# Re-timing of the projection, rotary and scratch-write stages ahead of and inside the attention score loop, with a new PSUM bank assignment

A Trainium2 kernel in raw Bass, reviewed for correctness before it was run.

## The reference

~~~python
import numpy as np
import jax
import jax.numpy as jnp
def _softmax(x, axis=-1):
    return jax.nn.softmax(x, axis=axis)
def _gelu(x):
    return jax.nn.gelu(x, approximate=True)
def _silu(x):
    return jax.nn.silu(x)
def _sigmoid(x):
    return jax.nn.sigmoid(x)
def _layernorm(x, axis=-1, eps=1e-05):
    m = jnp.mean(x, axis=axis, keepdims=True)
    v = jnp.var(x, axis=axis, keepdims=True)
    return (x - m) / jnp.sqrt(v + eps)
def _scatter_add(tgt, idx, src, axis=0):
    return tgt.at[idx].add(src)
def _segment_sum(src, seg, n):
    return jax.ops.segment_sum(src, seg, n)
kernel_name = 'mk_sandwich_d1_jaxref_r8_2ba04a'
def setup_inputs(seed: int=0):
    np.random.seed(seed)
    _w = jnp.asarray
    def _L0_attn_setup():
        import jax, jax.numpy as jnp
        import numpy as np
        DIM = 512
        N_HEADS = 32
        N_KV_HEADS = 8
        HEAD_DIM = DIM // N_HEADS
        N_REP = N_HEADS // N_KV_HEADS
        THETA = 10000.0
        B, S = (4, 128)
        def _rope_cos_sin(seq_len):
            freqs = 1.0 / THETA ** (jnp.arange(0, HEAD_DIM, 2, dtype=jnp.float32) / HEAD_DIM)
            t = jnp.arange(seq_len, dtype=jnp.float32)
            ang = jnp.outer(t, freqs)
            return (jnp.cos(ang), jnp.sin(ang))
        def _apply_rope(x, cos, sin):
            xr = x[..., 0::2]
            xi = x[..., 1::2]
            c = cos[None, :, None, :]
            s = sin[None, :, None, :]
            out_r = xr * c - xi * s
            out_i = xr * s + xi * c
            return jnp.stack([out_r, out_i], axis=-1).reshape(x.shape)
        key = jax.random.key(seed)
        ks = jax.random.split(key, 5)
        sc = 1.0 / np.sqrt(DIM).astype(np.float32)
        x = jax.random.normal(ks[0], (B, S, DIM), jnp.float32)
        wq = jax.random.normal(ks[1], (DIM, N_HEADS * HEAD_DIM), jnp.float32) * sc
        wk = jax.random.normal(ks[2], (DIM, N_KV_HEADS * HEAD_DIM), jnp.float32) * sc
        wv = jax.random.normal(ks[3], (DIM, N_KV_HEADS * HEAD_DIM), jnp.float32) * sc
        wo = jax.random.normal(ks[4], (N_HEADS * HEAD_DIM, DIM), jnp.float32) * sc
        return {'x': x, 'wq': wq, 'wk': wk, 'wv': wv, 'wo': wo}
    _L0_attn_in = _L0_attn_setup()
    def _L0_ffn_setup():
        import jax, jax.numpy as jnp
        import numpy as np
        BATCH, TOK, DIM, OUT = (4, 256, 512, 512)
        E, R, TOP_K = (8, 16, 2)
        SCALING = 16.0 / R
        key = jax.random.key(seed)
        ks = jax.random.split(key, 6)
        return {'x': jax.random.normal(ks[0], (BATCH, TOK, DIM), dtype=jnp.float32), 'W_base': jax.random.normal(ks[1], (OUT, DIM), dtype=jnp.float32) / np.sqrt(DIM), 'b_base': jax.random.normal(ks[2], (OUT,), dtype=jnp.float32) * 0.01, 'W_gate': jax.random.normal(ks[3], (E, DIM), dtype=jnp.float32) * 0.01, 'A': jax.random.normal(ks[4], (E, R, DIM), dtype=jnp.float32) / np.sqrt(DIM), 'B': jax.random.normal(ks[5], (OUT, OUT // OUT * R * 0 + R), dtype=jnp.float32)[None].repeat(E, 0) * 0.0 + jax.random.normal(ks[5], (E, OUT, R), dtype=jnp.float32) * 0.02}
    _L0_ffn_in = _L0_ffn_setup()
    _d = {'L0_attn_x': _L0_attn_in['x'], 'L0_attn_wq': _L0_attn_in['wq'], 'L0_attn_wk': _L0_attn_in['wk'], 'L0_attn_wv': _L0_attn_in['wv'], 'L0_attn_wo': _L0_attn_in['wo'], 'L0_ffn_W_base': _L0_ffn_in['W_base'], 'L0_ffn_b_base': _L0_ffn_in['b_base'], 'L0_ffn_W_gate': _L0_ffn_in['W_gate'], 'L0_ffn_A': _L0_ffn_in['A'], 'L0_ffn_B': _L0_ffn_in['B']}
    _x0 = _d['L0_attn_x']
    _d['L0_attn_x'] = jax.random.normal(jax.random.fold_in(jax.random.key(seed), 1), (4, 256, 512), dtype=_x0.dtype)
    del _x0
    return _d
def reference(L0_attn_x, L0_attn_wq, L0_attn_wk, L0_attn_wv, L0_attn_wo, L0_ffn_W_base, L0_ffn_b_base, L0_ffn_W_gate, L0_ffn_A, L0_ffn_B):
    def _L0_attn_ref(x, wq, wk, wv, wo):
        import jax, jax.numpy as jnp
        import numpy as np
        DIM = 512
        N_HEADS = 32
        N_KV_HEADS = 8
        HEAD_DIM = DIM // N_HEADS
        N_REP = N_HEADS // N_KV_HEADS
        THETA = 10000.0
        B, S = (4, 128)
        def _rope_cos_sin(seq_len):
            freqs = 1.0 / THETA ** (jnp.arange(0, HEAD_DIM, 2, dtype=jnp.float32) / HEAD_DIM)
            t = jnp.arange(seq_len, dtype=jnp.float32)
            ang = jnp.outer(t, freqs)
            return (jnp.cos(ang), jnp.sin(ang))
        def _apply_rope(x, cos, sin):
            xr = x[..., 0::2]
            xi = x[..., 1::2]
            c = cos[None, :, None, :]
            s = sin[None, :, None, :]
            out_r = xr * c - xi * s
            out_i = xr * s + xi * c
            return jnp.stack([out_r, out_i], axis=-1).reshape(x.shape)
        bsz, seq_len, _ = x.shape
        q = (x @ wq).reshape(bsz, seq_len, N_HEADS, HEAD_DIM)
        k = (x @ wk).reshape(bsz, seq_len, N_KV_HEADS, HEAD_DIM)
        v = (x @ wv).reshape(bsz, seq_len, N_KV_HEADS, HEAD_DIM)
        cos, sin = _rope_cos_sin(seq_len)
        q = _apply_rope(q, cos, sin)
        k = _apply_rope(k, cos, sin)
        k = jnp.repeat(k, N_REP, axis=2)
        v = jnp.repeat(v, N_REP, axis=2)
        scores = jnp.einsum('bqhd,bkhd->bhqk', q, k) / np.float32(np.sqrt(HEAD_DIM))
        mask = jnp.triu(jnp.full((seq_len, seq_len), -jnp.inf, dtype=scores.dtype), k=1)
        scores = scores + mask
        attn = jax.nn.softmax(scores.astype(jnp.float32), axis=-1).astype(q.dtype)
        out = jnp.einsum('bhqk,bkhd->bqhd', attn, v).reshape(bsz, seq_len, N_HEADS * HEAD_DIM)
        return out @ wo
    def _L0_ffn_ref(x, W_base, b_base, W_gate, A, B):
        import jax, jax.numpy as jnp
        import numpy as np
        BATCH, TOK, DIM, OUT = (4, 256, 512, 512)
        E, R, TOP_K = (8, 16, 2)
        SCALING = 16.0 / R
        result = jnp.einsum('bnd,od->bno', x, W_base) + b_base
        logits = jnp.einsum('bnd,ed->bne', x, W_gate)
        probs = jax.nn.softmax(logits.astype(jnp.float32), axis=-1)
        top_p, top_i = jax.lax.top_k(probs, TOP_K)
        top_p = top_p / jnp.sum(top_p, axis=-1, keepdims=True)
        top_p = top_p.astype(x.dtype)
        route_w = jnp.sum(jax.nn.one_hot(top_i, E, dtype=x.dtype) * top_p[..., None], axis=-2)
        h = jnp.einsum('bnd,erd->bner', x, A)
        hw = h * route_w[..., None]
        delta = jnp.einsum('bner,eor->bno', hw, B)
        return result + delta * SCALING
    x = L0_attn_x
    x = x + _layernorm(_L0_attn_ref(_layernorm(x, axis=-1), L0_attn_wq, L0_attn_wk, L0_attn_wv, L0_attn_wo), axis=-1)
    x = x + _layernorm(_L0_ffn_ref(_layernorm(x, axis=-1), L0_ffn_W_base, L0_ffn_b_base, L0_ffn_W_gate, L0_ffn_A, L0_ffn_B), axis=-1)
    return x
_drawn_inputs = setup_inputs
def setup_inputs(seed=0):
    import zlib
    import numpy as np
    out = dict(_drawn_inputs(seed))
    spreads = {}
    factors = {'L0_ffn_b_base': 8.0}
    for name, (base, spread) in spreads.items():
        noise = np.random.default_rng([zlib.crc32(name.encode()), seed]).standard_normal(out[name].shape)
        drawn = base * np.exp(spread * noise) if base else spread * noise
        out[name] = jnp.asarray(drawn.astype(out[name].dtype))
    for name, factor in factors.items():
        out[name] = (out[name] * factor).astype(out[name].dtype)
    return out
~~~

## The kernel before

This version passed the check below.

Parts that the change does not touch are left out, as marked.

~~~python
from contextlib import ExitStack
import numpy as np
import concourse.bass as bass
from concourse import mybir
F32 = mybir.dt.float32
F32R = mybir.dt.float32r
BF16 = mybir.dt.bfloat16
U32 = mybir.dt.uint32
ALU = mybir.AluOpType
ACT = mybir.ActivationFunctionType
AX = mybir.AxisListType
P = 128
BATCH, SEQ, DIM = 4, 256, 512
HEADS, KV_HEADS, HEAD_DIM = 32, 8, 16
REP = HEADS // KV_HEADS
FREQS = HEAD_DIM // 2
EXPERTS, RANK = 8, 16
EPS = 1e-5
TOKENS = BATCH * SEQ
TILES = TOKENS // P
KC = DIM // P
HALF = TOKENS // 2
GROUP_KV = 4
GROUP_HEADS = GROUP_KV * REP
GROUPS = BATCH * KV_HEADS // GROUP_KV
UNITS = BATCH * KV_HEADS
PARTS = 3
MAX_PARTS = 2
RUNS = ((0, 3), (3, 2), (5, 1))
TERMS = 6
SROWS = TERMS * HEAD_DIM
TROWS = SROWS + MAX_PARTS
RING = 5
PRING = 8
ST_LAG = 9
MAX_LAG = 6
PV_LAG = 14
STEPS = 4 * (GROUPS - 1) + PV_LAG + 3
DIVIDE = {28: 0, 36: 1}
ATTN_HIGH_0, ATTN_HIGH_1, ATTN_LOW = 30, 38, {32: 0, 39: 1}
MAX_STEP = {4 * gi + MAX_LAG - (gi == GROUPS - 1): gi for gi in range(GROUPS)}
LOADS = {7: 4, 15: 5, 18: 6, 22: 7}
VECTOR_OUT = 5
EARLY = {UNITS + ST_LAG - 1: 0, STEPS - 2: 1}
EARLY_OUT = {UNITS + 2: 0, UNITS + ST_LAG - 1: 1}
ROPE_3 = {0: 1, 1: 2}
MATMULS_4 = (1, 1, 1, 1, 1)
ROTATE_4, SPLIT_HIGH_4, SPLIT_MIDDLE_4, WRITE_4 = 5, 10, 12, 14
SPLIT_WEIGHTS = {15 + j: j for j in range(8)}
CAT = DIM + EXPERTS * RANK + EXPERTS
CATH = CAT // 2
YB = DIM - CATH
MASKED = -(2.0 ** 127)
def build(nc, x, wq, wk, wv, wo, wcat, lora_b, bias, tables, ident, maskq, iota, out):
    ctx = ExitStack()
    with ctx:
        place = {}
        def sb(name, shape, dt=F32):
            place[name] = nc.sbuf_base
            return ctx.enter_context(nc.sbuf_tensor(name, shape, dt))
        def over(name, shape, region, column):
            return nc.alloc_sbuf_tensor_at(name, shape, F32R, offset=place[region] + 4 * column)
        def sem(name):
            return ctx.enter_context(nc.semaphore(name))
        x_sb = sb("x_sb", [P, TILES, DIM])
        region_c = sb("region_c", [P, 7168])
        wq_sb = region_c[:, 0:2048].rearrange("p (c n) -> p c n", c=KC)
        wk_sb = region_c[:, 2048:2560].rearrange("p (c n) -> p c n", c=KC)
        wv_sb = region_c[:, 2560:3072].rearrange("p (c n) -> p c n", c=KC)
        tab_sb = region_c[:, 3072:4096].rearrange("p (a n) -> p a n", a=4)
        parts = region_c[:, 4096:7168].bitcast(BF16).rearrange("p (a i s n) -> p a i s n", a=2, i=2, s=PARTS)
        wo_h = over("wo_h", [P, REP, DIM], "region_c", 0)
        attn_h = over("attn_h", [P, 2, REP * SEQ], "region_c", 2048)
        wcat_h = over("wcat_h", [P, KC, CAT], "region_c", 4096)
        wo_sb = sb("wo_sb", [P, REP, DIM])
        wcat_sb = sb("wcat_sb", [P, KC, CAT])
        wo_l = over("wo_l", [P, REP, DIM], "wo_sb", 0)
        wcat_l = over("wcat_l", [P, KC, CAT], "wcat_sb", 0)
        lora_b_sb = sb("lora_b_sb", [P, DIM])
        bias_sb = sb("bias_sb", [P, DIM])
# ... lines 81 to 127 left out
        ps = ctx.enter_context(nc.psum_tensor("ps", [P, 8, 512], F32))
        q_scr = nc.dram_tensor("q_scr", [2, SROWS, GROUP_HEADS, TOKENS], BF16, kind="Internal").ap()
        k_scr = nc.dram_tensor("k_scr", [2, SROWS, KV_HEADS, HALF], BF16, kind="Internal").ap()
        r_scr = nc.dram_tensor("r_scr", [GROUPS, 64, 64], F32, kind="Internal").ap()
# ... lines 132 to 202 left out
        hwt_psum = sem("hwt_psum")
        hwt_ready = sem("hwt_ready")
        y_psum = sem("y_psum")
        y_ready = sem("y_ready")
        z2_ready = sem("z2_ready")
        out_ready = sem("out_ready")
        last_ready = sem("last_ready")
        out_stored = [sem(f"out_stored{i}") for i in range(2)]
        SETS = [(0, 0), "K", (0, 1), (1, 0), (1, 1)]
        SET_BANKS = [(2, 3), (4, 5), (6, 7), (2, 3), (4, 5)]
        set_of = {s: i for i, s in enumerate(SETS)}
        WRITES_Q = WRITES_K = 16 * 2 * len(RUNS)
        quarters = [(w[:, j, :], h[:, j, :], l[:, j, :]) for w, h, l in ((wo_sb, wo_h, wo_l), (wcat_sb, wcat_h, wcat_l))
                    for j in range(4)]
        def wait_o(engine, count):
            late = count - 2 * VECTOR_OUT
            engine.wait_ge(o_ready[late > 0], late if late > 0 else count)
        def copy_o(engine, copy, gi, qt):
            engine.wait_ge(o_psum, 2 * gi + qt + 1)
            if gi >= 2 and qt == 0:
                engine.wait_ge(den_loaded[(gi - 2) % 4], 64 * ((gi - 2) // 4 + 1))
                engine.wait_ge(num_loaded[(gi - 2) % 4], 64 * ((gi - 2) // 4 + 1))
            copy(o_sb[:, gi % 2, :, qt * P:(qt + 1) * P], ps[:, 6 + qt, :].rearrange("p (r n) -> p r n", r=REP))\
                .then_inc(o_ready[gi >= VECTOR_OUT], 1)
        block = ctx.enter_context(nc.Block())
        @block.sync
        def _(sp):
            sp.dma_start(x_sb[:, 0, :], x[0:P, :]).then_inc(x_loaded[0], 16)
            sp.dma_start(ident_sb[:, :], ident).then_inc(ident_loaded, 16)
            sp.dma_start(wv_sb[:, :, :], wv.rearrange("(c p) n -> p c n", p=P)).then_inc(wv_loaded, 16)
            wq_v = wq.rearrange("(c p) n -> p c n", p=P)
            for t in range(1, TILES):
                if t == 4:
                    sp.dma_start(wq_sb[:, :, 0:256], wq_v[:, :, 0:256]).then_inc(wq_loaded[0], 16)
                sp.dma_start(x_sb[:, t, :], x[t * P:(t + 1) * P, :]).then_inc(x_loaded[t], 16)
            sp.dma_start(tab_sb[:, :, :], tables).then_inc(tab_loaded, 16)
            sp.dma_start(wk_sb[:, :, :], wk.rearrange("(c p) n -> p c n", p=P)).then_inc(wk_loaded, 16)
            sp.dma_start(wq_sb[:, :, 256:512], wq_v[:, :, 256:512]).then_inc(wq_loaded[1], 16)
            sp.dma_start(mask_f[:, :], maskq).then_inc(mask_loaded, 16)
            sp.dma_start(wo_sb[:, :, :], wo.rearrange("(r p) n -> p r n", p=P)).then_inc(late_loaded, 16)
            sp.dma_start(wcat_sb[:, :, :], wcat.rearrange("(c p) n -> p c n", p=P)).then_inc(late_loaded, 16)
            sp.dma_start(lora_b_sb[:, :], lora_b).then_inc(late_loaded, 16)
            sp.dma_start(bias_sb[:, :], bias.partition_broadcast(P)).then_inc(late_loaded, 16)
            sp.dma_start(iota_sb[:, :], iota).then_inc(late_loaded, 16)
            def write_q(i):
                half, g = SETS[i]
                dst = q_scr[g].rearrange("(s i f) h n -> i (f h) s n", s=TERMS, i=2)
                for ri in range(2):
                    if i == 4:
                        sp.wait_ge(late_low, ri + 1)
                    else:
                        sp.wait_ge(part_l[ri], i + 1)
                    sp.wait_ge(part_m, 2 * i + 1 + ri)
                    for first, count in RUNS:
                        sp.dma_start(dst[ri, :, first:first + count, half * HALF:(half + 1) * HALF],
                                     parts[:, i % 2, ri, 0:count, :]).then_inc(scr_written[i], 16)
            def write_k(part, half):
                i = set_of["K"]
                first, count = RUNS[part]
                dst = k_scr[half].rearrange("(s i f) h n -> i (f h) s n", s=TERMS, i=2)
                for ri in range(2):
                    if part == 0:
                        sp.wait_ge(part_h, 2 * i + 1 + ri)
                    elif part == 1:
                        sp.wait_ge(part_m, 2 * i + 1 + ri)
                    else:
                        sp.wait_ge(part_l[ri], i + 1)
                    rows = parts[half * 64:half * 64 + 64, i % 2, ri, part:part + 1, :]
                    sp.dma_start(dst[ri, :, first:first + count, :], rows.broadcast_to([64, count, HALF]))\
                        .then_inc(k_written[half], 16)
            def wait_ring(gi):
                if gi >= RING:
                    sp.wait_ge(t_psum, 2 * GROUP_KV * (gi - RING + 1))
                elif gi >= 2:
                    sp.wait_ge(xnt_psum, TILES)
            def load_q(gi):
                b, g = divmod(gi, 2)
                sp.wait_ge(scr_written[set_of[b // 2, g]], WRITES_Q)
                wait_ring(gi)
                sp.dma_start(qst[0:SROWS, gi % RING, :, :], q_scr[g, :, :, b * SEQ:(b + 1) * SEQ])\
                    .then_inc(qk_loaded[gi % RING], 16)
            def load_k(gi):
                b, g = divmod(gi, 2)
                sp.wait_ge(k_written[b // 2], WRITES_K)
                wait_ring(gi)
                sp.dma_start(kst[0:SROWS, gi % RING, :, :],
                             k_scr[b // 2, :, g * GROUP_KV:(g + 1) * GROUP_KV, (b % 2) * SEQ:(b % 2 + 1) * SEQ])\
                    .then_inc(qk_loaded[gi % RING], 16)
            def send_out(gi):
# ... lines 292 to 305 left out
            def spread_rden(gi):
                b, g = divmod(gi, 2)
                sp.wait_ge(rden_stored[g], 16 * (b + 1))
                if b >= 1:
                    sp.wait_ge(attn_ready, b)
                src = r_scr[gi].rearrange("(j c) n -> j (c n)", j=GROUP_KV)
                sp.dma_start(rden_bc[64 * g:64 * g + 64, :],
                             src.unsqueeze(0).broadcast_to([HEAD_DIM, GROUP_KV, REP * SEQ])).then_inc(rden_loaded[gi % 4], 16)
            write_q(0)
            load_q(0)
            load_q(2)
            for part in range(PARTS):
                for half in range(2):
                    write_k(part, half)
            load_k(0)
            load_k(1)
            write_q(2)
            load_q(1)
            load_k(2)
            load_k(3)
            load_q(3)
            write_q(3)
            for n in range(MAX_LAG, STEPS + 5):
                for lag, count, what in ((PV_LAG + 3, GROUPS, send_out),
                                         (PV_LAG + 6, GROUPS, store_rden),
                                         (PV_LAG + 7, GROUPS, spread_rden)):
                    gi, r = divmod(n - lag, 4)
                    if r == 0 and 0 <= gi < count:
                        what(gi)
                if n == WRITE_4:
                    write_q(4)
                if n in LOADS:
                    load_k(LOADS[n])
                    load_q(LOADS[n])
            for t in range(TILES):
                if t < TILES - 1:
                    sp.wait_ge(out_ready, t + 1)
                else:
                    sp.wait_ge(last_ready, 1)
                sp.dma_start(out[t * P:(t + 1) * P, :], out_sb[:, t % 2, :]).then_inc(out_stored[t % 2], 16)
# ... lines 346 to 348 left out
        def _(pool):
# ... lines 350 to 355 left out
            pool.wait_ge(pool_const, 4)
            for i in range(len(SETS) - 1):
                a = i % 2
                pool.wait_ge(rope_mul, i + 1)
                if i >= 2:
                    pool.wait_ge(part_l[1], i - 1)
                    pool.wait_ge(part_h, 2 * (i - 2) + 2)
                pool.tensor_tensor(rot[:, a, 1, :], rope_t[:, a, 2, :], rope_t[:, a, 3, :], ALU.add).then_inc(rot_i, 1)
                pool.wait_ge(rot_i, i + 1)
                pool.wait_ge(part_h, 2 * i + 2)
                pool.tensor_tensor(resid[:, a, 1, :], rot[:, a, 1, :], parts[:, a, 1, 0, :], ALU.subtract)\
                    .then_inc(resid1[1], 1)
                pool.wait_ge(resid1[1], i + 1)
                pool.wait_ge(part_m, 2 * i + 2)
                pool.tensor_tensor(parts[:, a, 1, 2, :], resid[:, a, 1, :], parts[:, a, 1, 1, :], ALU.subtract)\
                    .then_inc(part_l[1], 1)
            def rotate_late():
                cos, sin = (tab_sb[:, j, :].unsqueeze(1).broadcast_to([P, 2, SEQ]) for j in range(2))
                re, im = (late_set[:, i, :].rearrange("p (b n) -> p b n", b=2) for i in range(2))
                pool.wait_ge(late_copied, 2)
                for j, (val, table) in enumerate(((re, cos), (im, sin), (re, sin), (im, cos))):
                    pool.tensor_tensor(late_mul[:, j, :].rearrange("p (b n) -> p b n", b=2), val, table, ALU.mult)\
                        .then_inc(late_multiplied, 1)
                for i, op in enumerate((ALU.subtract, ALU.add)):
                    pool.wait_ge(late_multiplied, 2 * i + 2)
                    pool.tensor_tensor(late_rot[:, i, :], late_mul[:, 2 * i, :], late_mul[:, 2 * i + 1, :], op)\
                        .then_inc(late_rotated, 1)
            def leave_late():
                for i in range(2):
                    pool.wait_ge(late_rotated, i + 1)
                    pool.wait_ge(part_h, 2 * 4 + 1 + i)
                    pool.tensor_tensor(late_resid[i], late_rot[:, i, :], parts[:, 0, i, 0, :], ALU.subtract)\
                        .then_inc(late_left, 1)
            def low_late():
                for i in range(2):
                    pool.wait_ge(late_left, i + 1)
                    pool.wait_ge(part_m, 2 * 4 + 1 + i)
                    pool.tensor_tensor(parts[:, 0, i, 2, :], late_resid[i], parts[:, 0, i, 1, :], ALU.subtract)\
                        .then_inc(late_low, 1)
            def divide(b):
# ... lines 396 to 414 left out
            for n in range(STEPS):
                u = n - ST_LAG
                if 0 <= u < UNITS:
                    pool.wait_ge(exp_done, 2 * u + 2)
                    blocks = probs[:, u % PRING, 0:3:2, :].rearrange("p a (r q) -> p a r q", r=REP)
                    pool.affine_select(out=blocks, in_=blocks, compare_op=ALU.is_ge, fill=0.0, base=0,
                                       pattern=[[0, 2], [0, REP], [1, P]], channel_multiplier=-1)\
                        .then_inc(probs_masked, 1)
                if n == ROTATE_4:
                    rotate_late()
                if n == SPLIT_HIGH_4:
                    leave_late()
                if n == SPLIT_MIDDLE_4:
                    low_late()
                if n in EARLY:
                    residuals(EARLY[n])
                gi, k = divmod(n, GROUP_KV)
                if k == 0 and 1 <= gi <= GROUPS:
                    full = nmax[:, (gi - 1) % 2, :, :]
                    high, low = (nmax_p[:, :, j, :] for j in range(MAX_PARTS))
                    pool.wait_ge(s12_free, n)
                    if gi >= 2:
                        pool.wait_ge(mt_psum, gi - 1)
                    pool.tensor_copy(high, full).then_inc(nmax_high, 1)
                    pool.wait_ge(nmax_high, gi)
                    pool.tensor_tensor(low, full, high, ALU.subtract).then_inc(nmax_split, 1)
                if n in DIVIDE:
                    divide(DIVIDE[n])
                if n in ATTN_LOW:
                    attn_low_part(ATTN_LOW[n])
                if n in SPLIT_WEIGHTS:
                    j = SPLIT_WEIGHTS[n]
                    pool.wait_ge(weight_high, j + 1)
                    whole, high, low = quarters[j]
                    pool.tensor_tensor(low, whole, high.bitcast(F32), ALU.subtract).then_inc(weight_low, 1)
            divide(BATCH - 2)
# ... lines 451 to 457 left out
        def _(act):
# ... lines 459 to 466 left out
            def copy_xnt(t):
                act.wait_ge(xnt_psum, t + 1)
                nc.scalar.copy(xn_t[:, :, t * P:(t + 1) * P], ps[:, t % 2, :].rearrange("p (c n) -> p c n", c=KC))\
                    .then_inc(xnt_ready, 1)
            def split_high(i):
                a = i % 2
                for ri, ready in enumerate((rot_r, rot_i)):
                    if i == 4:
                        act.wait_ge(late_rotated, ri + 1)
                    else:
                        act.wait_ge(ready, i + 1)
                    if i >= 2:
                        if SETS[i - 2] == "K":
                            act.wait_ge(k_written[0], WRITES_K)
                            act.wait_ge(k_written[1], WRITES_K)
                        else:
                            act.wait_ge(scr_written[i - 2], WRITES_Q)
                    nc.scalar.copy(parts[:, a, ri, 0, :], (late_rot if i == 4 else rot[:, a])[:, ri, :])\
                        .then_inc(part_h, 1)
            def split_middle(i):
                a = i % 2
                for ri in range(2):
                    if i == 4:
                        act.wait_ge(late_left, ri + 1)
                    else:
                        act.wait_ge(resid1[ri], i + 1)
                    nc.scalar.copy(parts[:, a, ri, 1, :], late_resid[ri] if i == 4 else resid[:, a, ri, :])\
                        .then_inc(part_m, 1)
            def copy_v(g):
                act.wait_ge(v_psum, g + 1)
                act.wait_ge(pool_const, 3)
# ... lines 498 to 503 left out
                sqrt(0, t)
                copy_xnt(t - 1)
            sqrt(0, 4)
            copy_xnt(3)
            for t in range(5, TILES):
                sqrt(0, t)
            copy_v(0)
            for t in range(4, TILES):
                copy_xnt(t)
            split_high(0)
            split_middle(0)
            copy_v(1)
            for i in range(1, 4):
                split_high(i)
                split_middle(i)
            def normalise(k, t, dst, src, ready):
                nc.scalar.activation(dst, src, ACT.Identity, scale=rstd[:, k, t:t + 1],
                                     bias=nmr[:, k, t:t + 1]).then_inc(ready, 1)
            def attn_high_part(b):
                act.wait_ge(attn_ready, b + 1)
                if b == 0:
                    act.wait_ge(late_rotated, 2)
                if b >= 2:
                    act.wait_ge(wo_psum, 2 * (b - 2) + 2)
                    act.wait_ge(attn_high, b)
                nc.scalar.copy(attn_h[:, b % 2, :], attn_t[:, b, :]).then_inc(attn_high, 1)
            def high_of_transpose(t):
                act.wait_ge(xn1t_psum, t + 1)
                if t >= 2:
                    act.wait_ge(cat_psum, t - 1)
                nc.scalar.copy(xn1_h[:, t % 2, :, :], ps[:, 2, :].rearrange("p (c n) -> p c n", c=KC))\
                    .then_inc(xn1_high, 1)
            def tile_step(s):
# ... lines 537 to 568 left out
            for n in range(STEPS):
                u = n - ST_LAG
                if 0 <= u < UNITS:
                    act.wait_ge(t_psum, 2 * u + 1)
                    if u == 0:
                        act.wait_ge(proj_psum, len(SETS))
                        act.wait_ge(v_psum, 2)
                    if u == 2:
                        act.wait_ge(rot_r, 4)
                        act.wait_ge(rot_i, 4)
                    if u == 5:
                        act.wait_ge(part_l[0], 4)
                        act.wait_ge(part_l[1], 4)
                    if u >= PRING:
                        act.wait_ge(o_psum, 2 * ((u - PRING) // 4 + 1))
# ... lines 584 to 614 left out
                if n == ROTATE_4:
                    act.wait_ge(proj_psum, len(SETS))
                    for i in range(2):
                        nc.scalar.copy(late_set[:, i, :], ps[:, SET_BANKS[4][i], :]).then_inc(late_copied, 1)
                if n == SPLIT_HIGH_4:
                    split_high(4)
# ... lines 621 to 629 left out
        def _(dve):
            chained = [0]
            def link(*instructions):
                for ins in instructions:
                    ins.then_inc(dve_chain, 1)
                chained[0] += len(instructions)
                dve.wait_ge(dve_chain, chained[0])
            def ln_stats(k, t, src):
                link(nc.vector.bn_stats(stats[:, k, t, :], src))
                nc.vector.bn_aggr(mv[:, k, t, :], stats[:, k, t, :]).then_inc(var_ready[k], 1)
            def ln_scale(k, t):
# ... lines 641 to 644 left out
                nc.vector.scalar_tensor_tensor(out=nmr[:, k, t:t + 1], in0=mv[:, k, t, 0:1], scalar=-1.0,
                                               in1=rstd[:, k, t:t + 1], op0=ALU.mult, op1=ALU.mult)\
                    .then_inc(scaled[k], 1)
            def ln_apply(k, t, dst, src):
                return nc.vector.tensor_scalar(dst, src, mv[:, k, t, 0:1], rstd[:, k, t:t + 1],
                                               ALU.subtract, ALU.mult)
            def input_norm(t):
                ln_scale(0, t)
                ln_apply(0, t, xn_sb[:, t, :], x_sb[:, t, :]).then_inc(xn_ready, 1)
            for t in range(TILES):
                dve.wait_ge(x_loaded[t], 16)
                ln_stats(0, t, x_sb[:, t, :])
                if t >= 1:
                    input_norm(t - 1)
            input_norm(TILES - 1)
            dve.wait_ge(ident_loaded, 16)
            dve.wait_ge(mask_loaded, 16)
            nc.vector.tensor_copy(ident_bf[:, :], ident_sb[:, :]).then_inc(bf_const, 1)
            nc.vector.tensor_copy(mask_bf[:, :, :], mask_f[:, :].unsqueeze(1).broadcast_to([P, REP, P]))\
                .then_inc(bf_const, 1)
            dve.wait_ge(tab_loaded, 16)
            def rope(i, step):
                a = i % 2
                if step == 0:
                    tab = 2 if SETS[i] == "K" else 0
                    cos, sin = (tab_sb[:, tab + j, :].unsqueeze(1).broadcast_to([P, 2, SEQ]) for j in range(2))
                    re, im = (ps[:, bank, :].rearrange("p (b n) -> p b n", b=2) for bank in SET_BANKS[i])
                    dve.wait_ge(proj_psum, i + 1)
                    if i >= 2:
                        dve.wait_ge(rot_r, i - 1)
                        dve.wait_ge(rot_i, i - 1)
                    for j, (val, table) in enumerate(((re, cos), (im, sin), (re, sin), (im, cos))):
                        last = nc.vector.tensor_tensor(rope_t[:, a, j, :].rearrange("p (b n) -> p b n", b=2), val,
                                                       table, ALU.mult)
                    last.then_inc(rope_mul, 1)
                elif step == 1:
                    dve.wait_ge(rope_mul, i + 1)
                    if i >= 2:
                        dve.wait_ge(part_l[0], i - 1)
                    nc.vector.tensor_tensor(rot[:, a, 0, :], rope_t[:, a, 0, :], rope_t[:, a, 1, :], ALU.subtract)\
                        .then_inc(rot_r, 1)
                    dve.wait_ge(part_h, 2 * i + 1)
                    nc.vector.tensor_tensor(resid[:, a, 0, :], rot[:, a, 0, :], parts[:, a, 0, 0, :], ALU.subtract)\
                        .then_inc(resid1[0], 1)
                else:
                    dve.wait_ge(resid1[0], i + 1)
                    dve.wait_ge(part_m, 2 * i + 1)
                    nc.vector.tensor_tensor(parts[:, a, 0, 2, :], resid[:, a, 0, :], parts[:, a, 0, 1, :],
                                            ALU.subtract).then_inc(part_l[0], 1)
            for i in range(3):
                for step in range(3):
                    rope(i, step)
            rope(3, 0)
            def invert(gi):
                rows = slice(64 * (gi % 2), 64 * (gi % 2) + 64)
                dve.wait_ge(den_loaded[gi % 4], 64 * (gi // 4 + 1))
                if gi >= 2:
                    dve.wait_ge(rden_stored[gi % 2], 16 * (gi // 2))
                nc.vector.reciprocal(rden_pk[rows, :], den_pk[rows, :]).then_inc(rden_ready, 1)
            def gating_choice(t):
                ga = gate[:, t % 2, :]
                logits = ps[:, 5 + 2 * (t % 2), YB + EXPERTS * RANK:CATH]
# ... lines 707 to 713 left out
            def gating_weights(t):
# ... lines 715 to 725 left out
                nc.vector.scalar_tensor_tensor(out=hw[:, t % 2, :].rearrange("p (e r) -> p e r", r=RANK),
                                               in0=down.rearrange("p (e r) -> p e r", r=RANK), scalar=ga[:, 3:4],
                                               in1=ga[:, 40:48].unsqueeze(2).broadcast_to([P, EXPERTS, RANK]),
                                               op0=ALU.mult, op1=ALU.mult).then_inc(hw_ready, 1)
            def add_bias(t):
# ... lines 731 to 779 left out
            for n in range(STEPS):
                gi, k = divmod(n, GROUP_KV)
                if n < UNITS:
# ... lines 783 to 789 left out
                    nc.vector.tensor_reduce(nmax[:, gi % 2, 1, heads],
                                            ps[:, 1:3, :].rearrange("p a (r k) -> p r a k", r=REP),
                                            AX.XY, ALU.max, negate=True).then_inc(s12_free, 1)
                if n in ROPE_3:
                    rope(3, ROPE_3[n])
                if n == ATTN_HIGH_1:
                    dve.wait_ge(attn_ready, 2)
# ... lines 797 to 812 left out
        def _(pe):
            pe.wait_ge(ident_loaded, 16)
            def turn_x(t):
                pe.wait_ge(xn_ready, t + 1)
                if t >= 2:
                    pe.wait_ge(xnt_ready, t - 1)
                for c in range(KC):
                    last = nc.tensor.transpose(ps[:, t % 2, c * P:(c + 1) * P], xn_sb[:, t, c * P:(c + 1) * P],
                                               ident_sb[:, :])
                last.then_inc(xnt_psum, 1)
            def project(i, first=0, count=2 * KC):
                if i >= 3:
                    pe.wait_ge(rope_mul, i - 2)
                if SETS[i] == "K":
                    pe.wait_ge(wk_loaded, 16)
                    pe.wait_ge(xnt_ready, TILES)
                    for ri in range(2):
                        for c in range(KC):
                            for half in range(2):
                                last = nc.tensor.matmul(ps[64 * half:64 * half + 64, SET_BANKS[i][ri], :],
                                                        wk_sb[:, c, 64 * ri:64 * ri + 64],
                                                        xn_t[:, c, half * HALF:(half + 1) * HALF],
                                                        start=(c == 0), stop=(c == KC - 1))
                else:
                    half, g = SETS[i]
                    pe.wait_ge(wq_loaded[g], 16)
                    if i == 2:
                        pe.wait_ge(v_ready, 2)
                    pe.wait_ge(xnt_ready, 4 * half + 4)
                    for m in range(first, first + count):
                        ri, c = divmod(m, KC)
                        col = (2 * g + ri) * P
                        last = nc.tensor.matmul(ps[:, SET_BANKS[i][ri], :], wq_sb[:, c, col:col + P],
                                                xn_t[:, c, half * HALF:(half + 1) * HALF],
                                                start=(c == 0), stop=(c == KC - 1))
                if first + count == 2 * KC:
                    last.then_inc(proj_psum, 1)
            def project_v(t):
                pe.wait_ge(wv_loaded, 16)
                pe.wait_ge(xnt_ready, t + 1)
                for c in range(KC):
                    last = nc.tensor.matmul(ps[:, 6 + t // 4, (t % 4) * P:(t % 4 + 1) * P],
                                            xn_t[:, c, t * P:(t + 1) * P], wv_sb[:, c, :],
                                            start=(c == 0), stop=(c == KC - 1))
                if t % 4 == 3:
                    last.then_inc(v_psum, 1)
            def turn_and_project_v(first):
                for t in range(first, first + 4):
                    turn_x(t)
                    if t > first:
                        project_v(t - 1)
                project_v(first + 3)
            turn_and_project_v(0)
            project(0)
            turn_and_project_v(4)
            for i in range(1, 4):
                project(i)
            project(4, 0, 2 * KC - sum(MATMULS_4))
            def scores(n):
                gi, k = divmod(n, GROUP_KV)
                slot = gi % RING
                if k == 0:
                    pe.wait_ge(qk_loaded[slot], 32 * (gi // RING + 1))
                if n == 0:
                    pe.wait_ge(bf_const, 2)
                    pe.wait_ge(v_ready, 2)
                    pe.wait_ge(rope_mul, 4)
                    pe.wait_ge(pool_const, 4)
                else:
                    pe.wait_ge(s0_free, n)
                gj, r = divmod(n - MAX_LAG - 1, 4)
                if r == 0 and 0 <= gj < GROUPS:
                    pe.wait_ge(mrow_ready, gj + 1)
                nc.tensor.matmul(ps[:, 0, :], ident_bf[:, :], mask_bf[:, :, :].rearrange("p r k -> p (r k)"),
                                 start=True, stop=False, skip_group_check=True)
                for r in range(REP):
# ... lines 889 to 924 left out
                    last = nc.tensor.matmul(ps[:, 3 + j, :], kst[0:TROWS, slot, k, kt * P:(kt + 1) * P],
                                            qst[0:TROWS, slot, k * REP:(k + 1) * REP, qt * P:(qt + 1) * P],
                                            start=True, stop=True)
                    if j != 1:
                        last.then_inc(t_psum, 1)
            def attend(gi, piece):
                b, g = divmod(gi, 2)
                qt, kt = ((0, 0), (1, 0), (1, 1))[piece]
                pe.wait_ge(probs_masked, 4 * gi + 4)
                if gi >= 1 and kt == 0:
                    wait_o(pe, 2 * gi - 1 + qt)
                for j in range(GROUP_KV):
                    u = gi * GROUP_KV + j
                    last = nc.tensor.matmul(ps[32 * j:32 * j + 32, 6 + qt, :],
                                            v_aug[:, 2 * b + kt, g * GROUP_KV + j, :],
                                            probs[:, u % PRING, qt + kt, :],
                                            start=(kt == 0), stop=(kt == qt))
                if kt == qt:
                    last.then_inc(o_psum, 1)
            def project_out(t):
# ... lines 945 to 955 left out
                for i, (attn, w, r) in enumerate(terms):
                    col = r * SEQ + (t % 2) * P
                    last = nc.tensor.matmul(ps[:, (t + 1) % 2, :], attn[:, col:col + P], w[:, r, :],
                                            start=(i == 0), stop=(i == len(terms) - 1))
                last.then_inc(wo_psum, 1)
            def turn_mid(t):
                pe.wait_ge(xn1_ready, t + 1)
                if t >= 1:
                    pe.wait_ge(xn1_low, t)
                for c in range(KC):
                    last = nc.tensor.transpose(ps[:, 2, c * P:(c + 1) * P], xn1_sb[:, t % 2, c * P:(c + 1) * P],
                                               ident_sb[:, :])
# ... lines 968 to 983 left out
            def turn_hw(t):
                pe.wait_ge(hw_ready, t + 1)
                if t >= 1:
                    pe.wait_ge(hwt_ready, t)
                nc.tensor.transpose(ps[:, 3, 0:P], hw[:, t % 2, :], ident_sb[:, :]).then_inc(hwt_psum, 1)
            def up_projection(t):
                pe.wait_ge(hwt_ready, t + 1)
# ... lines 991 to 1011 left out
                if 0 <= t3 < TILES:
                    up_projection(t3)
            for n in range(STEPS):
                if n < UNITS:
                    scores(n)
                if 0 <= n - ST_LAG < UNITS:
                    scores_t(n - ST_LAG)
                if n < UNITS:
                    scores_more(n)
                if n < len(MATMULS_4):
                    project(4, 2 * KC - sum(MATMULS_4[n:]), MATMULS_4[n])
                if n in MAX_STEP:
                    turn_max(MAX_STEP[n], n)
                gi, r = divmod(n - PV_LAG, 4)
                if r < 3 and 0 <= gi < GROUPS:
                    attend(gi, r)
                if n in EARLY_OUT:
                    project_out(EARLY_OUT[n])
            for s in range(2, TILES + 3):
                tile_step(s)
def rotary_tables():
# ... lines 1033 to 1035 left out
    rows_k = (np.arange(P) % 64) // KV_HEADS
    return np.stack([f(angles).T[rows] for rows in (rows_q, rows_k) for f in (np.cos, np.sin)], axis=1)\
        .astype(np.float32)
def kernel(L0_attn_x, L0_attn_wq, L0_attn_wk, L0_attn_wv, L0_attn_wo, L0_ffn_W_base, L0_ffn_b_base, L0_ffn_W_gate,
# ... lines 1040 to 1051 left out
    arrays = {
        "x": arr(L0_attn_x).reshape(TOKENS, DIM), "wq": wq, "wk": wk, "wv": arr(L0_attn_wv), "wo": wo,
        "wcat": wcat, "lora_b": lora_b, "bias": arr(L0_ffn_b_base), "tables": rotary_tables(),
        "ident": np.eye(P, dtype=np.float32), "maskq": np.where(later, np.float32(MASKED), np.float32(0)),
        "iota": np.tile(np.arange(EXPERTS, dtype=np.float32), (P, 1)),
# ... lines 1057 to 1059 left out
    args = [nc.dram_tensor(n, a.shape, mybir.dt.from_np(a.dtype), kind="ExternalInput").ap() for n, a in arrays.items()]
    out = nc.dram_tensor("out", [TOKENS, DIM], F32, kind="ExternalOutput").ap()
# ... lines 1062 to 1065 left out
~~~

## The change

The change aims to start the score loop sooner. The third set takes over the banks of the first, and the fourth set moves to the banks that held v. Its rotation, and the rest of its matmuls, are spread over the first score steps through `FILL` and `ROPE_3`, and the late set follows a few steps behind. Half of the k scratch writes move to the scalar engine's DMA queue, and the input loads and the first normalisation are reordered so that the first transpose can begin earlier.

~~~diff
--- before.py
+++ after.py
@@ -38,15 +38,16 @@
 STEPS = 4 * (GROUPS - 1) + PV_LAG + 3
 DIVIDE = {28: 0, 36: 1}
 ATTN_HIGH_0, ATTN_HIGH_1, ATTN_LOW = 30, 38, {32: 0, 39: 1}
 MAX_STEP = {4 * gi + MAX_LAG - (gi == GROUPS - 1): gi for gi in range(GROUPS)}
-LOADS = {7: 4, 15: 5, 18: 6, 22: 7}
+LOADS = {7: 4, 16: 5, 18: 6, 22: 7}
 VECTOR_OUT = 5
 EARLY = {UNITS + ST_LAG - 1: 0, STEPS - 2: 1}
 EARLY_OUT = {UNITS + 2: 0, UNITS + ST_LAG - 1: 1}
-ROPE_3 = {0: 1, 1: 2}
-MATMULS_4 = (1, 1, 1, 1, 1)
-ROTATE_4, SPLIT_HIGH_4, SPLIT_MIDDLE_4, WRITE_4 = 5, 10, 12, 14
+ROPE_3 = {2: 0, 3: 1, 4: 2}
+FIRST_3 = 4
+FILL = {0: (3, 4, 2), 1: (3, 6, 2), 2: (4, 0, 1), 3: (4, 1, 1), 4: (4, 2, 2), 5: (4, 4, 2), 6: (4, 6, 2)}
+ROTATE_4, SPLIT_HIGH_4, SPLIT_MIDDLE_4, WRITE_4 = 7, 11, 13, 15
 SPLIT_WEIGHTS = {15 + j: j for j in range(8)}
 CAT = DIM + EXPERTS * RANK + EXPERTS
 CATH = CAT // 2
 YB = DIM - CATH
@@ -208,9 +209,9 @@
         out_ready = sem("out_ready")
         last_ready = sem("last_ready")
         out_stored = [sem(f"out_stored{i}") for i in range(2)]
         SETS = [(0, 0), "K", (0, 1), (1, 0), (1, 1)]
-        SET_BANKS = [(2, 3), (4, 5), (6, 7), (2, 3), (4, 5)]
+        SET_BANKS = [(2, 3), (4, 5), (2, 3), (6, 7), (4, 5)]
         set_of = {s: i for i, s in enumerate(SETS)}
         WRITES_Q = WRITES_K = 16 * 2 * len(RUNS)
         quarters = [(w[:, j, :], h[:, j, :], l[:, j, :]) for w, h, l in ((wo_sb, wo_h, wo_l), (wcat_sb, wcat_h, wcat_l))
                     for j in range(4)]
@@ -223,19 +224,35 @@
                 engine.wait_ge(den_loaded[(gi - 2) % 4], 64 * ((gi - 2) // 4 + 1))
                 engine.wait_ge(num_loaded[(gi - 2) % 4], 64 * ((gi - 2) // 4 + 1))
             copy(o_sb[:, gi % 2, :, qt * P:(qt + 1) * P], ps[:, 6 + qt, :].rearrange("p (r n) -> p r n", r=REP))\
                 .then_inc(o_ready[gi >= VECTOR_OUT], 1)
+        def write_k(engine, part, half):
+            i = set_of["K"]
+            first, count = RUNS[part]
+            dst = k_scr[half].rearrange("(s i f) h n -> i (f h) s n", s=TERMS, i=2)
+            for ri in range(2):
+                if part == 0:
+                    engine.wait_ge(part_h, 2 * i + 1 + ri)
+                elif part == 1:
+                    engine.wait_ge(part_m, 2 * i + 1 + ri)
+                else:
+                    engine.wait_ge(part_l[ri], i + 1)
+                rows = parts[half * 64:half * 64 + 64, i % 2, ri, part:part + 1, :]
+                engine.dma_start(dst[ri, :, first:first + count, :], rows.broadcast_to([64, count, HALF]))\
+                    .then_inc(k_written[half], 16)
         block = ctx.enter_context(nc.Block())
         @block.sync
         def _(sp):
             sp.dma_start(x_sb[:, 0, :], x[0:P, :]).then_inc(x_loaded[0], 16)
-            sp.dma_start(ident_sb[:, :], ident).then_inc(ident_loaded, 16)
-            sp.dma_start(wv_sb[:, :, :], wv.rearrange("(c p) n -> p c n", p=P)).then_inc(wv_loaded, 16)
             wq_v = wq.rearrange("(c p) n -> p c n", p=P)
             for t in range(1, TILES):
                 if t == 4:
                     sp.dma_start(wq_sb[:, :, 0:256], wq_v[:, :, 0:256]).then_inc(wq_loaded[0], 16)
                 sp.dma_start(x_sb[:, t, :], x[t * P:(t + 1) * P, :]).then_inc(x_loaded[t], 16)
+                if t == 1:
+                    sp.dma_start(ident_sb[:, :], ident).then_inc(ident_loaded, 16)
+                if t == 2:
+                    sp.dma_start(wv_sb[:, :, :], wv.rearrange("(c p) n -> p c n", p=P)).then_inc(wv_loaded, 16)
             sp.dma_start(tab_sb[:, :, :], tables).then_inc(tab_loaded, 16)
             sp.dma_start(wk_sb[:, :, :], wk.rearrange("(c p) n -> p c n", p=P)).then_inc(wk_loaded, 16)
             sp.dma_start(wq_sb[:, :, 256:512], wq_v[:, :, 256:512]).then_inc(wq_loaded[1], 16)
             sp.dma_start(mask_f[:, :], maskq).then_inc(mask_loaded, 16)
@@ -255,22 +272,8 @@
                     sp.wait_ge(part_m, 2 * i + 1 + ri)
                     for first, count in RUNS:
                         sp.dma_start(dst[ri, :, first:first + count, half * HALF:(half + 1) * HALF],
                                      parts[:, i % 2, ri, 0:count, :]).then_inc(scr_written[i], 16)
-            def write_k(part, half):
-                i = set_of["K"]
-                first, count = RUNS[part]
-                dst = k_scr[half].rearrange("(s i f) h n -> i (f h) s n", s=TERMS, i=2)
-                for ri in range(2):
-                    if part == 0:
-                        sp.wait_ge(part_h, 2 * i + 1 + ri)
-                    elif part == 1:
-                        sp.wait_ge(part_m, 2 * i + 1 + ri)
-                    else:
-                        sp.wait_ge(part_l[ri], i + 1)
-                    rows = parts[half * 64:half * 64 + 64, i % 2, ri, part:part + 1, :]
-                    sp.dma_start(dst[ri, :, first:first + count, :], rows.broadcast_to([64, count, HALF]))\
-                        .then_inc(k_written[half], 16)
             def wait_ring(gi):
                 if gi >= RING:
                     sp.wait_ge(t_psum, 2 * GROUP_KV * (gi - RING + 1))
                 elif gi >= 2:
@@ -312,16 +315,15 @@
                 sp.dma_start(rden_bc[64 * g:64 * g + 64, :],
                              src.unsqueeze(0).broadcast_to([HEAD_DIM, GROUP_KV, REP * SEQ])).then_inc(rden_loaded[gi % 4], 16)
             write_q(0)
             load_q(0)
-            load_q(2)
             for part in range(PARTS):
-                for half in range(2):
-                    write_k(part, half)
+                write_k(sp, part, 0)
             load_k(0)
             load_k(1)
             write_q(2)
             load_q(1)
+            load_q(2)
             load_k(2)
             load_k(3)
             load_q(3)
             write_q(3)
@@ -375,8 +377,9 @@
                 pool.wait_ge(late_copied, 2)
                 for j, (val, table) in enumerate(((re, cos), (im, sin), (re, sin), (im, cos))):
                     pool.tensor_tensor(late_mul[:, j, :].rearrange("p (b n) -> p b n", b=2), val, table, ALU.mult)\
                         .then_inc(late_multiplied, 1)
+            def sum_late():
                 for i, op in enumerate((ALU.subtract, ALU.add)):
                     pool.wait_ge(late_multiplied, 2 * i + 2)
                     pool.tensor_tensor(late_rot[:, i, :], late_mul[:, 2 * i, :], late_mul[:, 2 * i + 1, :], op)\
                         .then_inc(late_rotated, 1)
@@ -437,8 +440,10 @@
                         pool.wait_ge(mt_psum, gi - 1)
                     pool.tensor_copy(high, full).then_inc(nmax_high, 1)
                     pool.wait_ge(nmax_high, gi)
                     pool.tensor_tensor(low, full, high, ALU.subtract).then_inc(nmax_split, 1)
+                if n == ROTATE_4 + 1:
+                    sum_late()
                 if n in DIVIDE:
                     divide(DIVIDE[n])
                 if n in ATTN_LOW:
                     attn_low_part(ATTN_LOW[n])
@@ -509,14 +514,16 @@
                 sqrt(0, t)
             copy_v(0)
             for t in range(4, TILES):
                 copy_xnt(t)
-            split_high(0)
-            split_middle(0)
-            copy_v(1)
-            for i in range(1, 4):
+            for i in range(4):
                 split_high(i)
                 split_middle(i)
+                if i == 1:
+                    copy_v(1)
+                    write_k(act, 0, 1)
+                    write_k(act, 1, 1)
+                    write_k(act, 2, 1)
             def normalise(k, t, dst, src, ready):
                 nc.scalar.activation(dst, src, ACT.Identity, scale=rstd[:, k, t:t + 1],
                                      bias=nmr[:, k, t:t + 1]).then_inc(ready, 1)
             def attn_high_part(b):
@@ -653,9 +660,11 @@
                 ln_apply(0, t, xn_sb[:, t, :], x_sb[:, t, :]).then_inc(xn_ready, 1)
             for t in range(TILES):
                 dve.wait_ge(x_loaded[t], 16)
                 ln_stats(0, t, x_sb[:, t, :])
-                if t >= 1:
+                if t == 0:
+                    input_norm(0)
+                if t >= 2:
                     input_norm(t - 1)
             input_norm(TILES - 1)
             dve.wait_ge(ident_loaded, 16)
             dve.wait_ge(mask_loaded, 16)
@@ -693,9 +702,8 @@
                                             ALU.subtract).then_inc(part_l[0], 1)
             for i in range(3):
                 for step in range(3):
                     rope(i, step)
-            rope(3, 0)
             def invert(gi):
                 rows = slice(64 * (gi % 2), 64 * (gi % 2) + 64)
                 dve.wait_ge(den_loaded[gi % 4], 64 * (gi // 4 + 1))
                 if gi >= 2:
@@ -820,10 +828,10 @@
                     last = nc.tensor.transpose(ps[:, t % 2, c * P:(c + 1) * P], xn_sb[:, t, c * P:(c + 1) * P],
                                                ident_sb[:, :])
                 last.then_inc(xnt_psum, 1)
             def project(i, first=0, count=2 * KC):
-                if i >= 3:
-                    pe.wait_ge(rope_mul, i - 2)
+                if i in (2, 4):
+                    pe.wait_ge(rope_mul, i // 2)
                 if SETS[i] == "K":
                     pe.wait_ge(wk_loaded, 16)
                     pe.wait_ge(xnt_ready, TILES)
                     for ri in range(2):
@@ -835,9 +843,9 @@
                                                         start=(c == 0), stop=(c == KC - 1))
                 else:
                     half, g = SETS[i]
                     pe.wait_ge(wq_loaded[g], 16)
-                    if i == 2:
+                    if i == 3:
                         pe.wait_ge(v_ready, 2)
                     pe.wait_ge(xnt_ready, 4 * half + 4)
                     for m in range(first, first + count):
                         ri, c = divmod(m, KC)
@@ -863,21 +871,24 @@
                         project_v(t - 1)
                 project_v(first + 3)
             turn_and_project_v(0)
             project(0)
-            turn_and_project_v(4)
-            for i in range(1, 4):
-                project(i)
-            project(4, 0, 2 * KC - sum(MATMULS_4))
+            for t in range(4, TILES):
+                turn_x(t)
+            project(1)
+            for t in range(4, TILES):
+                project_v(t)
+            project(2)
+            project(3, 0, FIRST_3)
             def scores(n):
                 gi, k = divmod(n, GROUP_KV)
                 slot = gi % RING
                 if k == 0:
                     pe.wait_ge(qk_loaded[slot], 32 * (gi // RING + 1))
                 if n == 0:
                     pe.wait_ge(bf_const, 2)
                     pe.wait_ge(v_ready, 2)
-                    pe.wait_ge(rope_mul, 4)
+                    pe.wait_ge(rope_mul, 3)
                     pe.wait_ge(pool_const, 4)
                 else:
                     pe.wait_ge(s0_free, n)
                 gj, r = divmod(n - MAX_LAG - 1, 4)
@@ -930,8 +941,10 @@
             def attend(gi, piece):
                 b, g = divmod(gi, 2)
                 qt, kt = ((0, 0), (1, 0), (1, 1))[piece]
                 pe.wait_ge(probs_masked, 4 * gi + 4)
+                if gi == 0:
+                    pe.wait_ge(rope_mul, 4)
                 if gi >= 1 and kt == 0:
                     wait_o(pe, 2 * gi - 1 + qt)
                 for j in range(GROUP_KV):
                     u = gi * GROUP_KV + j
@@ -1017,10 +1030,10 @@
                 if 0 <= n - ST_LAG < UNITS:
                     scores_t(n - ST_LAG)
                 if n < UNITS:
                     scores_more(n)
-                if n < len(MATMULS_4):
-                    project(4, 2 * KC - sum(MATMULS_4[n:]), MATMULS_4[n])
+                if n in FILL:
+                    project(*FILL[n])
                 if n in MAX_STEP:
                     turn_max(MAX_STEP[n], n)
                 gi, r = divmod(n - PV_LAG, 4)
                 if r < 3 and 0 <= gi < GROUPS:
~~~

## The check

The check is the build for the chip, then a run in the instruction-level simulator with its race detector on. The run must end, and the outputs must be finite and agree with the reference within bounds. The ways it can end:

A. it passes
B. a data race: two accesses to the same memory (SBUF, PSUM or DRAM) that nothing orders, a PSUM bank conflict among them
C. a semaphore race: a wait that different increments can meet, or an increment or clear that is not ordered with a wait and can change what the wait sees
D. deadlock or hang: instructions wait on each other for ever, whether the build finds the cycle, the simulator stops, or the run times out
E. NaN or inf turns up in an output or on the way
F. wrong values: finite, but they differ from the reference by more than the check allows
G. a read of memory that was never written or still holds another tile's data, or an access out of bounds
H. the build refuses the kernel: no space, an operand or instruction that the hardware rules do not allow, or a check of the builder such as low-precision accumulation
I. the chip stops the program with an error

## The review, before the run

**PSUM banks, the main risk.** New `SET_BANKS` is (2,3), (4,5), (2,3), (6,7), (4,5). The Trainium skill's PSUM page says that two engines in one bank and quadrant at once is an error, so each reuse needs a wait.
- Banks 2,3, set 0 to set 2: `if i in (2, 4): pe.wait_ge(rope_mul, i // 2)` gives 1, so the DVE has read set 0.
- Banks 4,5, K to set 4: the same line gives 2, after `rope(1, 0)`.
- Banks 6,7, v to set 3: `if i == 3: pe.wait_ge(v_ready, 2)`.
- Bank 2, set 2 to scores: `rope_mul` 3 at `n == 0`. This also covers bank 3 for `scores_t`. Dropping from 4 is right because set 3 no longer lives there.
- Banks 6,7, set 3 to `attend`: the new `if gi == 0: pe.wait_ge(rope_mul, 4)`.
- Banks 4,5, set 4 to `scores_t(0)` at n=9: the scalar engine now reads them at n=7 instead of n=5. The PE's wait for this is in an omitted part.

**Matmul counts.** Set 3 runs m 0–3, then 4–5, then 6–7. Set 4 runs 0, 1, 2–3, 4–5, 6–7. Each accumulation group stays in its own bank with no other write between. `proj_psum` rises only at `first + count == 2 * KC`, in the order 1 to 5.

**Deadlock.**
- The PE stalls in `project(3, 0, FIRST_3)` for `copy_v(1)`, which follows `split_middle(1)`. That needs only `proj_psum` 2 and `v_psum` 2, both issued earlier.
- DVE n=2 waits for `proj_psum` 4, issued at PE n=1.
- DVE n=3 sets `rot_r` 4 and waits for `part_h` 7. The scalar engine is then in `split_high(3)`, which needs `rot_r` 4 and both `k_written` counts.
- DVE n=4 waits for `part_m` 7, which needs `resid1[0]` 4 and, through `split_high(3)` ahead of it on the scalar queue, `rot_i` 4.
- Pool finishes set 3 and enters its loop in time for `nmax_split` at n=4.
- Late chain: PE n=6, scalar n=7, Pool n=7 and n=8, scalar n=11, Pool n=11, scalar n=13, Pool n=13, SP n=15, loads at n=16. Every link goes forward, and scores for group 5 start at n=20.

**K scratch.** Each half gets 3 parts × 2 × 16 = 96 = `WRITES_K`. `k_written[0]` rises only from SP and `k_written[1]` only from the scalar queue. Waits are for the full count, as the skill's DMA page requires. `write_k(act, 2, 1)` waits for `part_l` 2, which DVE and Pool reach without `split_high(2)`. `split_high(3)` waits for both halves before overwriting slot 1 of `parts`.

**Reused SBUF.**
- `probs` over the projection buffers: u=0 waits for `proj_psum` 5, u=2 for `rot_r` and `rot_i` 4, u=5 for both `part_l` 4. All are counted, so later production is harmless.
- Slot 0 of `parts` for set 4 waits for `scr_written[2]`.
- `tab_sb` is read by Pool at n=7, and `attn_high_part(0)` waits for `late_rotated` 2.
- The late buffers' placement is not shown. SP issues `write_q(4)` at n=15, after `late_low` and `part_m`, and `send_out(0)` at n=17, so that order survives.

**Input order.** Tiles are normalised as 0, then 1 to 6, then 7, so `xn_ready` still counts in order. `input_norm(0)` needs only the square root of tile 0. The moved `ident` and `wv` loads keep their waits.

**Other.** `act.dma_start` is an ordinary HWDGE issue. Shapes, dtypes and arithmetic are unchanged. The visible uses of the removed `MATMULS_4` are all replaced.

**Least trust:** the order between the scalar copy of banks 4,5 at `ROTATE_4` and the PE's first `scores_t`. If it was only implied by `mrow_ready` and the old step 5, step 7 breaks it. The visible code favours an explicit wait: it repeats waits that program order already gives, such as `late_rotated` in `attn_high_part`, and `late_copied` exists as a semaphore.

Chances: A 83%, B 9%, C 1%, D 3%, E 0.5%, F 1.5%, G 1%, H 0.5%, I 0.5%.

Forecast: A

## The result

The version passed the check. It also gave the right result on a Trainium2 chip.

## Why

The version passed with the race detector on and was also right on a chip. No run with a wait taken out is shown, so each counterexample below is read from the code and was not run.

**Banks 2 and 3.** Set 0 and set 2 now share them. `if i in (2, 4): pe.wait_ge(rope_mul, i // 2)` makes `project(2)` wait for 1, which the DVE posts on the last of its four multiplies of set 0. The old test, `i >= 3`, would have skipped set 2 and let the PE write under the DVE's reads. For set 4 the same line gives 2, the K set in banks 4 and 5.

**The first scores.** `pe.wait_ge(rope_mul, 3)` covers set 2, which sits in bank 2 before the scores use it. On the printed lines, a count of 2 would have left the DVE's read of bank 2 unordered with the score matmuls. A count of 4 would have hung:
- The PE's wait stands in `scores(0)`.
- The end of set 3 stands later on the PE, at `1: (3, 6, 2)` in `FILL`.
- `rope(3, 0)` needs `proj_psum` 4, so the PE would wait for the DVE, and the DVE for a matmul behind that wait.

**Banks 6 and 7.** They pass from v to set 3 and then to the attention output. `if i == 3: pe.wait_ge(v_ready, 2)` orders the first handover. `pe.wait_ge(rope_mul, 4)` under `gi == 0` orders the second. A chain also seems to reach `attend(0, 0)` without it: `probs_masked` 4 needs exponentials that follow the scalar wait `rot_r` 4 at `u == 2`. Whether the check would pass without the explicit wait was not run.

**The scalar queue's order.** `copy_v(1)` and the three `write_k(act, ...)` calls stand after `split_middle(1)` and before `split_high(2)`. Both sides of that place matter.
- Before `split_middle(1)`, `write_k(act, 1, 1)` would wait for `part_m` counts posted later on the same queue.
- After `split_high(3)`, that function would wait for `k_written[1]`, whose DMAs would stand behind it.
- `copy_v(1)` after the loop would also hang. `split_high(3)`, first on the scalar queue, waits for `rot_r` 4. That needs set 3, which waits on the PE for `v_ready` 2, posted by the later `copy_v(1)`.

**K scratch counts.** Each half gets 3 parts × 2 × 16 = 96, which is `WRITES_K`. A wait for the whole total cannot be met by part of the DMAs.

**Set 3 in the loop.** The PE ends it at n=1 and the DVE reads it at n=2. The DVE posts a step's `s12_free` before that step's `rope`, so that release does not wait for it, though the releases of later steps stand behind it. At n=3 the DVE waits for `part_h` 7, which `split_high(3)` posts after its own waits for `rot_r` 4 and both `k_written` totals.

**The late set.** The PE ends it at n=6 and the scalar engine copies it at n=7. Pool multiplies at n=7 and sums at n=8. The high part is split at n=11, the middle and low parts at n=13. SP writes at n=15 and loads group 5 at n=16, and group 5 scores start at n=20. No link points backwards.

**Not settled.** The first `scores_t` writes bank 3 and upwards at n=9, two steps after the scalar copy out of banks 4 and 5. The printed lines do not show what orders the two. The same holds for `wo_h` over `wq_sb` and `wcat_h` over `parts`, which set 4 now uses later. The pass shows that these orders held, not which line made them.

## On a chip

This version has also given the right result on a Trainium2 chip. A simulator pass alone leaves the real timing of the engines and DMA queues open; the Trainium skill's PSUM page says that two engines meeting in one bank and quadrant raise an error and can spoil data. The statement about banks rests on that page.

## The review in hindsight

The forecast was right. The deciding step was to follow each bank through its new tenants and match a printed wait to each handover but the last one of banks 4 and 5, which it marked as open. It then placed the main links of set 3 and of the late chain in program order.

Three flaws are real. "Dropping from 4 is right because set 3 no longer lives there" gives only half the reason: with set 3 finishing at PE n=1, a count of 4 at n=0 would have hung the PE on its own later matmuls.

The review also passed over two overlays in `region_c`. `wo_h` starts at column 0, over `wq_sb`, which set 4 now reads until n=6. `wcat_h` starts at column 4096, over `parts`, from which SP now issues set 4's scratch writes at n=15. Both starts are in the printed `over` calls, so they belonged beside the doubt about banks 4 and 5.

"`probs` over the projection buffers" is stated as fact, though it is only inferred from the waits at `u == 0`, 2 and 5.

The place of least trust held.

## What to carry to other kernels

When buffers or banks get new tenants, list the tenants of each in order and match every handover to a wait whose count covers the previous tenant's last accesses. Work that moves into a later loop needs its waits checked both ways: too low a count can leave a race, and too high a count can make an engine wait for its own later instruction. When DMA issues move to another engine's queue, check that whatever that queue itself posts for them stands before them, and that whatever on that queue waits for them stands after. Include memory overlays whose last user has moved to a later step.
